# A change to a kernel

A Trainium2 kernel in raw Bass. Each change is traced through the code before it is run; then its result is given, and at the end why.

## The inputs

From the reference program:

~~~python
kernel_name = 'mk_decoder_postln_d2_seqx_r8_577a51'
~~~

The reference program's inputs, by name, type and shape:

~~~text
x: float32 [8, 256, 128]
ctx_1024: float32 [8, 512, 128]
L0_attn_ln_att_g: float32 [128]
L0_attn_ln_att_b: float32 [128]
L0_attn_ln_ffn_g: float32 [128]
L0_attn_ln_ffn_b: float32 [128]
L0_attn_att_time_decay: float32 [128]
L0_attn_att_time_first: float32 [128]
L0_attn_att_mix_k: float32 [128]
L0_attn_att_mix_v: float32 [128]
L0_attn_att_mix_r: float32 [128]
L0_attn_att_wk: float32 [128, 128]
L0_attn_att_wv: float32 [128, 128]
L0_attn_att_wr: float32 [128, 128]
L0_attn_att_wo: float32 [128, 128]
L0_attn_ffn_mix_k: float32 [128]
L0_attn_ffn_mix_r: float32 [128]
L0_attn_ffn_wk: float32 [128, 512]
L0_attn_ffn_wv: float32 [512, 128]
L0_attn_ffn_wr: float32 [128, 128]
L0_xattn_q_w: float32 [128, 128]
L0_xattn_k_w: float32 [128, 128]
L0_xattn_norm_w: float32 [128]
L0_xattn_gate_w: float32 [128, 128]
L0_xattn_gate_b: float32 [128]
L0_ffn_Wr: float32 [8, 128]
L0_ffn_W1: float32 [8, 128, 512]
L0_ffn_b1: float32 [8, 512]
L0_ffn_Wo: float32 [512, 128]
L0_ffn_bo: float32 [128]
L0_ffn_gamma: float32 [128]
L0_ffn_beta: float32 [128]
L1_attn_W_attn: float32 [128, 384]
L1_attn_b_attn: float32 [384]
L1_attn_W_proj: float32 [128, 128]
L1_attn_b_proj: float32 [128]
L1_xattn_Wq: float32 [1024, 128]
L1_xattn_bq: float32 [1024]
L1_xattn_Wk: float32 [1024, 128]
L1_xattn_bk: float32 [1024]
L1_xattn_Wv: float32 [1024, 128]
L1_xattn_bv: float32 [1024]
L1_xattn_Wo: float32 [128, 1024]
L1_ffn_Wr: float32 [128, 8]
L1_ffn_br: float32 [8]
L1_ffn_W1: float32 [8, 128, 512]
L1_ffn_b1: float32 [8, 512]
L1_ffn_W2: float32 [8, 512, 128]
L1_ffn_b2: float32 [8, 128]
~~~

## The kernel

This version passes the check below. Parts that the changes do not touch are left out, as marked.

~~~python
from contextlib import ExitStack
import concourse.bass as bass
from concourse import mybir
F32 = mybir.dt.float32
BF16 = mybir.dt.bfloat16
U32 = mybir.dt.uint32
ALU = mybir.AluOpType
ACT = mybir.ActivationFunctionType
AX = mybir.AxisListType
P = 128
D = 128
BATCH, SEQ, CTX = 8, 256, 512
GROUP = 2
ITERS = BATCH // GROUP
TOK = GROUP * SEQ
TT = TOK // P
QT = SEQ // P
KT = CTX // P
CT = GROUP * KT
LIN = 512
HT = LIN // P
E = 8
# ... lines 23 to 26 left out
PAIRS = XH // 2
# ... lines 28 to 37 left out
R_B2 = R_B1 + E * HT
# ... lines 39 to 52 left out
):
    with ExitStack() as stack:
        def sb(name, shape, dt=F32):
            return stack.enter_context(nc.sbuf_tensor(name, shape, dt))
        def semaphore(name):
# ... lines 58 to 60 left out
        fwv = sb("fwv", [P, HT, D])
# ... lines 62 to 68 left out
        b1a = sb("b1a", [E, LIN])
        wo0 = sb("wo0", [P, HT, D])
        wattn = sb("wattn", [P, 3 * D])
        wproj = sb("wproj", [P, D])
        xwT = sb("xwT", [P, 4, PAIRS, D])
        wr1 = sb("wr1", [P, E])
        w1b = sb("w1b", [P, E, LIN])
        w2b = sb("w2b", [P, E, HT, D])
# ... lines 77 to 84 left out
        ident = sb("ident", [P, P])
# ... lines 86 to 88 left out
        before = sb("before", [P, P], BF16)
# ... lines 90 to 127 left out
        XT = sb("XT", [P, TOK])
        ctx = sb("ctx", [P, CT, D])
        ctxT = sb("ctxT", [P, CT * P])
# ... lines 131 to 137 left out
        big = sb("big", [P, HT, TOK])
        big2 = sb("big2", [P, HT, TOK])
# ... lines 140 to 146 left out
        prob = att_c(2, CTX + SEQ)
        probT = att_c(2, CTX + SEQ)
# ... lines 149 to 156 left out
        ohT = sb("ohT", [E, TOK])
# ... lines 158 to 171 left out
        wq_s, wk_s = sb("wq_s", [P, D]), sb("wk_s", [P, D])
        cprob, cprobT = cross_c(2, CTX), cross_c(2, CTX)
# ... lines 174 to 188 left out
        hid = mix_c(2, HT, GROUP * CAP)
# ... lines 190 to 200 left out
        ps = stack.enter_context(nc.psum_tensor("ps", [P, 8, 512], F32))
        def bank(i):
            return ps[:, i, :]
# ... lines 204 to 213 left out
        x_loaded, ctx_loaded, out_stored = (semaphore(n) for n in ("x_loaded", "ctx_loaded", "out_stored"))
# ... lines 215 to 225 left out
        LAYERS = 6
        layer_done = semaphore("layer_done")
        xT_ps, xT_ready = semaphore("xT_ps"), semaphore("xT_ready")
        ctxT_ps, ctxT_ready = semaphore("ctxT_ps"), semaphore("ctxT_ready")
# ... lines 230 to 245 left out
        staged = semaphore("staged")
        q_ps, k_ps, vx_ps = semaphore("q_ps"), semaphore("k_ps"), semaphore("vx_ps")
# ... lines 248 to 264 left out
        loads = [
            (qw[:, :], q_w), (kw[:, :], k_w), (gw_raw[:, :], gate_w),
            (wr0_raw[:, :], m0_wr), (b1a[:, :], m0_b1), (wo0[:, :, :], half(m0_wo, D)),
# ... lines 268 to 279 left out
        rec_loads += [
# ... lines 281 to 284 left out
            (col_rows[R_B1:R_B1 + E * HT, :], m1_b1.rearrange("e (h p) -> (e h) p", p=P)),
# ... lines 286 to 297 left out
        for w in range(4):
            for g in range(0, PAIRS, 4):
                weight_turns.append(([xw_raw[:, w, g + i, :] for i in range(4)], xwT[:, w, g:g + 4, :]))
# ... lines 301 to 308 left out
        def at(view, it):
            if isinstance(it, int):
                return view[it, :, :, :]
            return view[bass.ds(it, 1), :, :, :].squeeze(0)
        block = stack.enter_context(nc.Block())
        @block.sync
        def _(sp):
            def load_x(it):
                sp.dma_start(X0[:, :, :], at(x_v, it)).then_inc(x_loaded, 16)
            def load_ctx(it):
                sp.dma_start(ctx[:, :, :], at(ctx_v, it)).then_inc(ctx_loaded, 16)
            def store(it):
                sp.wait_ge(layer_done, it * LAYERS + LAYERS)
# ... lines 322 to 328 left out
            with sp.Fori(0, ITERS - 1) as it:
                sp.wait_ge(layer_done, it * LAYERS + 1)
# ... lines 331 to 337 left out
        def _(pe):
            def turn(src, b):
                for t in range(TT):
                    last = pe.transpose(ps[:, b, t * P:(t + 1) * P], src[:, t, :], ident[:, :])
                return last
            def turn_x(it, n, layers):
                pe.wait_ge(layer_done, it * LAYERS + layers)
                turn(X, 0).then_inc(xT_ps, 1)
                pe.wait_ge(xT_ready, it * 5 + n)
            def token_major(b, lhs, w, row=None):
                for t in range(TT):
                    o = ps[:, b, t * D:(t + 1) * D]
                    if row is not None:
                        pe.matmul(o, ones[0:1, :], row, start=True, stop=False)
                    last = pe.matmul(o, lhs[:, t * P:(t + 1) * P], w, start=row is None, stop=True)
                return last
            def set_up(n):
                if n >= SETUP_BANKS:
                    pe.wait_ge(wT_sb, n - SETUP_BANKS + 1)
                b, i = n % SETUP_BANKS, n - N_TURNS
                if n < N_TURNS:
                    for g, src in enumerate(weight_turns[n][0]):
                        k = src.shape[0]
                        last = pe.transpose(ps[:, b, g * P:g * P + k], src, ident[0:k, 0:k])
                elif i == 0:
                    last = pe.matmul(ps[:, b, 0:D], qw[:, :], kw[:, :], start=True, stop=True)
                else:
                    last = pe.matmul(ps[:, b, 0:D], ones[0:1, :], row_of((V_GAMMA, V_BETA, V_NORMW, V_BO)[i - 1]),
                                     start=True, stop=True)
                last.then_inc(wT_ps, 1)
# ... lines 368 to 373 stand in the diff
            def rec_project(n):
                for i, (z, w, b) in enumerate(((zk, wk, 6), (zv, wv, 7), (zr, wr, 5))):
                    pe.wait_ge(mix_ready, n * 5 + i + 1)
                    pe.matmul(bank(b), w[:, :], z[:, :, :], start=True, stop=True).then_inc(kvr_ps, 1)
            def rec_attend(n):
                pe.wait_ge(wkv_ready, n + 1)
                token_major(6, rec[:, :, :].rearrange("p b s -> p (b s)"), wo[:, :]).then_inc(att_ps, 1)
            def rec_feed(n):
                pe.wait_ge(mix_ready, n * 5 + 4)
                for h, b in enumerate((6, 7, 5, 6)):
                    if h == 3:
                        pe.wait_ge(kf_relu, n * HT + 1)
                    pe.matmul(bank(b), fwk[:, h * P:(h + 1) * P], zk[:, :, :], start=True, stop=True)\
                        .then_inc(kf_ps, 1)
                pe.wait_ge(mix_ready, n * 5 + 5)
                pe.wait_ge(kf_relu, n * HT + 2)
                token_major(7, zr[:, :, :].rearrange("p b s -> p (b s)"), fwr[:, :]).then_inc(rf_ps, 1)
                pe.wait_ge(kf_ready, n * HT + HT)
                for t in range(TT):
                    for h in range(HT):
                        last = pe.matmul(ps[:, 5, t * D:(t + 1) * D], big2[:, h, t * P:(t + 1) * P],
                                         fwv[:, h, :], start=(h == 0), stop=(h == HT - 1))
                last.then_inc(ffn_ps, 1)
            def first_recurrent(n):
                rec_turn(n, 1)
                rec_project(n)
                pe.wait_ge(weights_loaded, 16 * len(loads))
                for i in range(1, N_SETUP):
# ... lines 402 to 416 stand in the diff
                pe.wait_ge(nT_ready, it + 1)
                pe.matmul(bank(3), qk_fold[:, :], nT[:, :], start=True, stop=True).then_inc(qp_ps, 1)
                pe.wait_ge(ctxT_ready, it * 2 + 2)
                pe.wait_ge(qp_ready, it + 1)
                def logits(t):
                    b, tq, base = t // QT, t % QT, 2 * (t % 2)
                    nk = (tq + 1) * P
                    q = qpT[:, t * P:(t + 1) * P]
                    pe.matmul(bank(base), q, ctxT[:, b * CTX:(b + 1) * CTX], start=True, stop=True)
                    k0 = b * SEQ + nk - P
                    if tq:
                        pe.matmul(ps[:, base + 1, 0:nk - P], q, nT[:, b * SEQ:k0], start=True, stop=True)
                    pe.matmul(ps[:, base + 1, nk - P:nk], ident_bf[:, :], causal[:, :], start=True, stop=False)
                    pe.matmul(ps[:, base + 1, nk - P:nk], q, nT[:, k0:k0 + P], start=False, stop=True)\
                        .then_inc(lg_ps, 1)
                def turn_probs(t):
                    pe.wait_ge(lg_exp, it * TT + t + 1)
                    for k in range(KT + t % QT + 1):
                        last = pe.transpose(psf[:, 4 * 512 + k * P:4 * 512 + (k + 1) * P],
                                            prob[:, t % 2, k * P:(k + 1) * P], ident[:, :])
                    last.then_inc(pT_ps, 1)
                def values(t):
# ... lines 439 to 442 left out
                    n = KT + tq + 1
                    for k in range(n):
                        v = ctx[:, b * KT + k, :] if k < KT else nTok[:, b * QT + k - KT, :]
# ... lines 446 to 450 left out
                token_major(7, XT, gwT[:, :], row_of(V_GATEB)).then_inc(gate_ps, 1)
                for t in range(TT):
                    turn_probs(t)
                    if t + 2 < TT:
                        logits(t + 2)
                    last = values(t)
                last.then_inc(av_ps, 1)
            def mixture_top1(it):
                turn_x(it, 2, 2)
                for t in range(TT):
                    last = pe.matmul(ps[:, 1, t * E:(t + 1) * E], XT[:, t * P:(t + 1) * P], wr0T[:, :],
                                     start=True, stop=True)
                last.then_inc(route_ps, 1)
                pe.wait_ge(onehot_ready, it + 1)
                for t in range(TT):
                    last = pe.transpose(ps[0:E, 2, t * P:(t + 1) * P], onehot[:, t, :], ident[:, :])
                last.then_inc(ohT_ps, 1)
                def pick_rows(e):
                    pe.matmul(bank(3 + e % 2), pick[:, e, :], ohT_bf[:, :], start=True, stop=True)\
                        .then_inc(pick_ps, 1)
                acc = (5, 6, 7, 0)
                pe.wait_ge(ohT_ready, it * 2 + 1)
# ... lines 473 to 487 stand in the diff
                for t in range(TT):
                    o = ps[:, 1, t * D:(t + 1) * D]
# ... lines 490 to 495 stand in the diff
                pe.matmul(bank(2), wattn[:, D:2 * D], XT[:, :], start=True, stop=True).then_inc(qkv_ps, 1)
                token_major(3, XT, wattn[:, 2 * D:3 * D], row_of(V_BV)).then_inc(qkv_ps, 1)
                for b in range(GROUP):
                    o = ps[0:CB, 4, b * D:(b + 1) * D]
                    pe.matmul(o, ones[0:1, 0:CB], row_of(V_BV), start=True, stop=False)
                    last = pe.matmul(o, XT[:, b * SEQ + P - CB:b * SEQ + P], wattn[:, 2 * D:3 * D],
                                     start=False, stop=True)
                last.then_inc(qkv_ps, 1)
                def scores(hh, u):
                    pe.wait_ge(qm_ready, it * NH + 2 * hh + u + 1)
                    for b in range(GROUP):
                        o = 2 * u + b
                        for tq in range(QT):
                            c = tq * KW
                            k0 = b * SEQ + tq * (SEQ - KW)
                            pe.matmul(ps[:, o, c:c + KW], ident_bf[:, :], sparse[:, c:c + KW], start=True, stop=False)
                            last = pe.matmul(ps[:, o, c:c + KW], qm[:, u, b * SEQ + tq * P:b * SEQ + (tq + 1) * P],
                                             kT[:, k0:k0 + KW], start=False, stop=True)
                    last.then_inc(s_ps, 1)
                def turn_probs(hh, u):
                    pe.wait_ge(s_exp, it * NH + 2 * hh + u + 1)
                    pe.wait_ge(so_ready, it * NH + 2 * hh + u + 1)
                    for t in range(TT):
                        lo = 0 if t % QT == 0 else CB
                        pe.transpose(ps[:, 4 + u, t * P:(t + 1) * P], SP_[:, u, t, lo:lo + P], ident[:, :])
                    for b in range(GROUP):
                        last = pe.transpose(ps[0:CB, 6 + u, b * P:(b + 1) * P], SP_[:, u, b * QT + 1, 0:CB], ident[:, :])
                    last.then_inc(sT_ps, 1)
                def values(hh, u):
# ... lines 525 to 527 left out
                    for t in range(TT):
                        c = GROUP * P + t * HD
                        first = t % QT == 0
                        last = pe.matmul(ps[:, 6 + u, c:c + HD], spT[:, u, t * P:(t + 1) * P],
                                         V[:, t, bass.ds(h * HD, HD)], start=True, stop=first)
                        if not first:
                            last = pe.matmul(ps[:, 6 + u, c:c + HD], spTs[:, u, t // QT, :],
                                             Vs[:, t // QT, bass.ds(h * HD, HD)], start=False, stop=True)
                    last.then_inc(so_ps, 1)
                def two_heads(hh, more):
                    turn_probs(hh, 0)
                    if more:
                        scores(hh + 1, 0)
                    turn_probs(hh, 1)
                    values(hh, 0)
                    if more:
                        scores(hh + 1, 1)
                    values(hh, 1)
                pe.wait_ge(qk_ready, it * 2 + 2)
                pe.wait_ge(v_ready, it * 2 + 2)
                scores(0, 0)
                scores(0, 1)
                with pe.Fori(0, NH // 2 - 1) as hh:
                    two_heads(hh, True)
                two_heads(NH // 2 - 1, False)
                pe.wait_ge(so_ready, it * NH + NH + 2)
# ... lines 554 to 573 stand in the diff
                        pe.wait_ge(q_ready, it * PAIRS + j + 1)
                        pe.wait_ge(k_ready, it * (2 * PAIRS) + 2 * j + 1)
                    if s == QT:
                        pe.wait_ge(k_ready, it * (2 * PAIRS) + 2 * j + 2)
                    r = slice(h * DK, (h + 1) * DK)
                    pe.matmul(bank(s % 2), QTs[r, u, t * P:(t + 1) * P],
                              KTs[r, u, (t // QT) * CTX:(t // QT + 1) * CTX], start=True, stop=True).then_inc(c_ps, 1)
                def turn_probs(j, s):
                    pe.wait_ge(c_exp, it * (NS * PAIRS) + j * NS + s + 1)
                    for k in range(KT):
                        last = pe.transpose(ps[:, 2 + s % 2, k * P:(k + 1) * P], cprob[:, s % 2, k * P:(k + 1) * P],
                                            ident[:, :])
                    last.then_inc(cT_ps, 1)
                def values(j, u, s):
                    h, t = s // TT, s % TT
                    if s == 0:
                        pe.wait_ge(vx_ready, it * (2 * PAIRS) + 2 * j + 2)
                    pe.wait_ge((cT_even, cT_odd)[s % 2], it * (NS * PAIRS // 2) + j * (NS // 2) + s // 2 + 1)
                    o = ps[:, 4 + u, t * P + h * DK:t * P + (h + 1) * DK]
                    for k in range(KT):
                        last = pe.matmul(o, cprobT[:, s % 2, k * P:(k + 1) * P],
                                         Vx[u][:, (t // QT) * KT + k, h * DK:(h + 1) * DK],
                                         start=(k == 0), stop=(k == KT - 1))
                    return last
                def turn_context(j):
                    pe.wait_ge(o_ready, it * PAIRS + j + 1)
                    turn(Cx, 6).then_inc(ctT_ps, 1)
                def project_out(j, b):
                    pe.wait_ge(ctT_ready, it * PAIRS + j + 1)
                    for t in range(TT):
                        last = pe.matmul(ps[:, b, t * D:(t + 1) * D], CTs[:, t * P:(t + 1) * P],
                                         xwT[:, 3, bass.ds(j, 1), :], start=True, stop=True)
                    last.then_inc(wo_ps, 1)
# ... lines 607 to 613 stand in the diff
                        pe.wait_ge(q_ready, it * PAIRS + j + 2)
                        project_k(7, 0)
                    if s == 3 and not first:
                        project_out(j - 1, 6)
                    if s == 4 and more:
                        pe.wait_ge(k_ready, it * (2 * PAIRS) + 2 * j + 3)
                        project_k(7, 1)
                    if s == 5 and more:
                        pe.wait_ge(wo_added, it * (PAIRS + 1) + j + 1)
                        project_v(j + 1, 6, 0)
                    if s == 6 and more:
                        pe.wait_ge(k_ready, it * (2 * PAIRS) + 2 * j + 4)
                        project_v(j + 1, 7, 1)
                def pair(j, u, first=False, more=True):
                    for s in range(NS):
                        turn_probs(j, s)
                        if s >= 1:
                            values(j, u, s - 1)
                        if s + 2 < NS:
                            scores(j, u, s + 2)
                        elif more:
# ... lines 635 to 645 stand in the diff
                with pe.Fori(0, PAIRS // 2 - 1) as jj:
                    pair(2 * jj + 1, 1)
                    pair(2 * jj + 2, 0)
                pair(PAIRS - 1, 1, more=False)
                turn_context(PAIRS - 1)
                project_out(PAIRS - 1, 7)
            def mixture_top2(it, more=True):
                turn_x(it, 5, 5)
                for t in range(TT):
                    o = ps[:, 1, t * E:(t + 1) * E]
                    pe.matmul(o, ones[0:1, :], rows[0:1, V_BR:V_BR + E], start=True, stop=False)
                    last = pe.matmul(o, XT[:, t * P:(t + 1) * P], wr1[:, :], start=False, stop=True)
                last.then_inc(r1_ps, 1)
                if more:
                    rec_turn(it + 1, 1)
                pe.wait_ge(two_hot, it + 1)
                for t in range(TT):
                    o = ps[:, 2, t * E:(t + 1) * E]
                    if t % QT:
                        pe.matmul(o, ones_bf[:, :], A_bf[:, t - 1, :], start=True, stop=False)
                    last = pe.matmul(o, before[:, :], A_bf[:, t, :], start=(t % QT == 0), stop=True)
                last.then_inc(pos_ps, 1)
# ... lines 668 to 675 left out
                for t in range(TT):
                    for k in range(SB):
                        n = min(P, SLOTS - k * P)
                        last = pe.transpose(ps[0:n, k, t * P:(t + 1) * P], comb[:, t, k * P:k * P + n], ident[:, :])
                last.then_inc(combT_ps, 1)
                if more:
                    rec_project(it + 1)
                pe.wait_ge(xb_ready, it * GROUP + GROUP)
                pe.wait_ge(combT_ready, it + 1)
                W = GROUP * CAP
                def up(e):
                    for h in range(HT):
                        last = pe.matmul(ps[:, e % 2, h * W:(h + 1) * W], w1b[:, e, h * P:(h + 1) * P],
                                         xb[:, :, e * CAP:(e + 1) * CAP], start=True, stop=True)
                    last.then_inc(hid_ps, 1)
                def down(e):
                    pe.wait_ge(hid_ready, it * E + e + 1)
                    if e >= 2:
                        pe.wait_ge(y_ready, it * E + e - 1)
                    for h in range(HT):
                        last = pe.matmul(ps[:, 2 + e % 2, 0:W], w2b[:, e, h, :], hid[:, e % 2, h, :],
                                         start=(h == 0), stop=(h == HT - 1))
                    last.then_inc(y_ps, 1)
                up(0)
                for e in range(E):
# ... lines 701 to 706 stand in the diff
                        n = min(P, SLOTS - k * P)
                        last = pe.transpose(ps[0:n, b, k * D:(k + 1) * D], yT[:, b, k * P:k * P + n], ident[:, :])
                    last.then_inc(ysl_ps, 1)
                for t in range(TT):
                    if t % QT == 0:
                        pe.wait_ge(ysl_ready, it * GROUP + t // QT + 1)
                    for k in range(SB):
                        n = min(P, SLOTS - k * P)
                        last = pe.matmul(ps[:, 4, t * D:(t + 1) * D], combT[0:n, k, t * P:(t + 1) * P],
# ... lines 716 to 722 stand in the diff
                memory(it)
                mixture_top1(it)
                sparse_attention(it)
                cross_attention(it)
                mixture_top2(it, more)
            first_recurrent(0)
            with pe.Fori(0, ITERS - 1) as it:
                group(it)
            group(ITERS - 1, more=False)
        @block.scalar
        def _(act):
            def copy(dst, src):
                return act.activation(dst, src, ACT.Copy)
            def set_up(n):
                act.wait_ge(wT_ps, n + 1)
                b = n % SETUP_BANKS
                if n >= N_TURNS:
                    dst, src = (qk_fold, gamma_bc, beta_bc, normw_bc, bo_bc)[n - N_TURNS][:, :], ps[:, b, 0:D]
                else:
                    srcs, dst = weight_turns[n]
                    src = tiles(b) if len(srcs) == 4 else ps[:, b, 0:srcs[0].shape[0]]
                copy(dst, src).then_inc(wT_sb, 1)
            set_up(0)
            act.wait_ge(wT_sb, 1)
            act.activation(decay_e[:, :], col(R_DECAY), ACT.Exp).then_inc(cols_ready, 1)
            act.wait_ge(cols_ready, 5)
# ... lines 749 to 754 stand in the diff
                    .then_inc(hT_ready, 1)
            def rec_projected(n):
                for i, (dst, b) in enumerate(((kS, 6), (vS, 7))):
                    act.wait_ge(kvr_ps, n * 3 + i + 1)
                    copy(dst[:, :, :], seqs(b)).then_inc(kvr_ready, 1)
            def rec_exp(n, i):
                act.wait_ge(wkv_arg, n * 4 + i + 1)
                act.activation(ex[i][:, :, :], ex[i][:, :, :], ACT.Exp).then_inc(wkv_exp, 1)
            def rec_receptance(n):
                act.wait_ge(kvr_ps, n * 3 + 3)
                act.activation(rS[:, :, :], seqs(5), ACT.Sigmoid).then_inc(kvr_ready, 1)
            def rec_rectify(n):
                for h, b in enumerate((6, 7, 5, 6)):
                    act.wait_ge(kf_ps, n * HT + h + 1)
                    act.activation(big[:, h, :], bank(b), ACT.Relu).then_inc(kf_relu, 1)
                act.wait_ge(rf_ps, n + 1)
                act.activation(rf[:, :, :], tiles(7), ACT.Sigmoid).then_inc(rf_ready, 1)
            def first_recurrent(n):
                rec_turned(n, 1, R_LNG, R_LNB)
                rec_projected(n)
                for i in range(4):
                    rec_exp(n, i)
# ... lines 777 to 782 stand in the diff
                act.wait_ge(layer_done, it * LAYERS + 1)
                for t in range(TT):
                    if t:
                        act.drain()
# ... lines 787 to 795 stand in the diff
                act.wait_ge(qp_ps, it + 1)
                act.activation(qpT[:, :], bank(3), ACT.Copy, scale=float(D) ** -0.5).then_inc(qp_ready, 1)
                def exps(t):
                    n = CTX + (t % QT + 1) * P
                    act.wait_ge(lg_max, it * TT + t + 1)
                    lo = 2 * (t % 2) * 512
                    act.activation(prob[:, t % 2, 0:n], psf[:, lo:lo + n], ACT.Exp, bias=nmax[:, t:t + 1],
                                   accum_out=rsum[:, 0, t:t + 1]).then_inc(lg_exp, 1)
                exps(0)
                exps(1)
                for t in range(TT):
                    n = CTX + (t % QT + 1) * P
                    act.wait_ge(pT_ps, it * TT + t + 1)
                    copy(probT[:, 0, 0:n], psf[:, 4 * 512:4 * 512 + n]).then_inc(pT_ready, 1)
                    if t + 2 < TT:
                        exps(t + 2)
                act.wait_ge(gate_ps, it + 1)
                act.activation(alpha[:, :, :], tiles(7), ACT.Sigmoid).then_inc(alpha_ready, 1)
            def mixture_top1(it):
                x_turned(it, 2)
                act.wait_ge(ohT_ps, it + 1)
                copy(ohT_bf[:, :], ps[0:E, 2, :]).then_inc(ohT_ready, 1)
                copy(ohT[:, :], ps[0:E, 2, :]).then_inc(ohT_ready, 1)
                for h, b in enumerate((5, 6, 7, 0)):
                    act.wait_ge(pre_ps, it * HT + h + 1)
                    act.activation(big[:, h, :], bank(b), ACT.Gelu).then_inc(inter_ready, 1)
            def sparse_attention(it):
                x_turned(it, 3)
                act.wait_ge(qkv_ps, it * 4 + 1)
                act.activation(qT[:, :], bank(1), ACT.Identity, bias=battq_scaled[:, 0:1], scale=float(HD) ** -0.5)\
                    .then_inc(qk_ready, 1)
                act.wait_ge(qkv_ps, it * 4 + 2)
                act.activation(kT[:, :], bank(2), ACT.Identity, bias=col(R_BATT + 1)).then_inc(qk_ready, 1)
                act.wait_ge(qkv_ps, it * 4 + 3)
                copy(V[:, :, :], tiles(3)).then_inc(v_ready, 1)
                act.wait_ge(qkv_ps, it * 4 + 4)
                copy(Vs[:, :, :], ps[0:CB, 4, 0:GROUP * D].rearrange("p (b d) -> p b d", b=GROUP))\
                    .then_inc(v_ready, 1)
                def exps(hh, u):
                    act.wait_ge(s_max, it * NH + 2 * hh + u + 1)
                    for t in range(TT):
                        c = (t % QT) * KW
                        last = act.activation(SP_[:, u, t, :], ps[:, 2 * u + t // QT, c:c + KW], ACT.Exp,
                                              bias=snm[:, u, t:t + 1], accum_out=srs[:, u, t:t + 1])
                    last.then_inc(s_exp, 1)
                def turned(hh, u):
                    act.wait_ge(sT_ps, it * NH + 2 * hh + u + 1)
                    copy(spT[:, u, :], bank(4 + u)).then_inc(sT_ready, 1)
                exps(0, 0)
                exps(0, 1)
                with act.Fori(0, NH // 2 - 1) as hh:
                    turned(hh, 0)
                    turned(hh, 1)
                    exps(hh + 1, 0)
                    exps(hh + 1, 1)
                turned(NH // 2 - 1, 0)
                turned(NH // 2 - 1, 1)
# ... lines 853 to 859 stand in the diff
                    act.activation(QTs[:, u, :], bank(b), ACT.Identity, bias=bq_scaled[:, bass.ds(j, 1)],
                                   scale=float(DK) ** -0.5).then_inc(q_ready, 1)
                def keys(j, u, b, seq):
                    if seq == 0 or isinstance(j, int):
                        act.wait_ge(k_ps, it * (2 * PAIRS) + 2 * j + seq + 1)
                    act.wait_ge(cols_ready, 5)
                    act.activation(KTs[:, u, seq * CTX:(seq + 1) * CTX], bank(b), ACT.Identity,
                                   bias=cols[:, bass.ds(R_BK + j, 1)]).then_inc(k_ready, 1)
                def exps(j, u, s):
                    act.wait_ge(c_max, it * (NS * PAIRS) + j * NS + s + 1)
                    act.activation(cprob[:, s % 2, :], bank(s % 2), ACT.Exp, bias=nmax[:, s:s + 1],
                                   accum_out=rsum[:, u, s:s + 1]).then_inc(c_exp, 1)
                def context(j):
                    act.wait_ge(ctT_ps, it * PAIRS + j + 1)
                    act.wait_ge(cols_ready, 5)
                    act.activation(CTs[:, :], bank(6), ACT.Identity, bias=cols[:, bass.ds(R_BV + j, 1)])\
                        .then_inc(ctT_ready, 1)
                def pair(j, u, first=False, more=True):
                    for s in range(NS):
                        if s + 1 < NS:
                            exps(j, u, s + 1)
                        elif more:
                            exps(j + 1, 1 - u, 0)
                        if s % 2:
                            act.wait_ge(cT_ps, it * (NS * PAIRS) + j * NS + s + 1)
                            copy(cprobT[:, 1, :], bank(3)).then_inc(cT_odd, 1)
                        if s == 1 and more:
                            queries(j + 1, 1 - u, 7)
                        if s == 2 and not first:
                            context(j - 1)
                        if s == 3 and more:
# ... lines 891 to 899 stand in the diff
                    pair(2 * jj + 1, 1)
                    pair(2 * jj + 2, 0)
                pair(PAIRS - 1, 1, more=False)
                context(PAIRS - 1)
            def mixture_top2(it, more=True):
                x_turned(it, 5)
                if more:
                    rec_turned(it + 1, 1, R_LNG, R_LNB)
                act.wait_ge(e1_arg, it + 1)
                act.activation(ex1[:, :, :], ex1[:, :, :], ACT.Exp).then_inc(e1_exp, 1)
                for b in range(GROUP):
                    act.wait_ge(xb_ps, it * GROUP + b + 1)
                    copy(xb[:, b, :], ps[:, 3 + b, 0:SLOTS]).then_inc(xb_ready, 1)
                act.wait_ge(combT_ps, it + 1)
                for k in range(SB):
                    n = min(P, SLOTS - k * P)
                    last = copy(combT[0:n, k, :], ps[0:n, k, :])
                last.then_inc(combT_ready, 1)
                if more:
                    rec_projected(it + 1)
                W = GROUP * CAP
                def relu(e):
                    act.wait_ge(hid_ps, it * E + e + 1)
                    for h in range(HT):
                        last = act.activation(hid[:, e % 2, h, :], ps[:, e % 2, h * W:(h + 1) * W], ACT.Relu,
                                              bias=col(R_B1 + e * HT + h))
                    last.then_inc(hid_ready, 1)
                relu(0)
                for e in range(E):
                    if e + 1 < E:
                        relu(e + 1)
                    if more and e < 4:
                        rec_exp(it + 1, e)
                    if more and e == 4:
                        rec_receptance(it + 1)
                    act.wait_ge(y_ps, it * E + e + 1)
                    act.activation(yT[:, :, e * CAP:(e + 1) * CAP],
                                   ps[:, 2 + e % 2, 0:W].rearrange("p (b c) -> p b c", b=GROUP),
                                   ACT.Identity, bias=col(R_B2 + e)).then_inc(y_ready, 1)
                for b in range(GROUP):
                    act.wait_ge(ysl_ps, it * GROUP + b + 1)
                    for k in range(SB):
                        n = min(P, SLOTS - k * P)
# ... lines 943 to 948 stand in the diff
                memory(it)
                mixture_top1(it)
                sparse_attention(it)
                cross_attention(it)
                mixture_top2(it, more)
            first_recurrent(0)
            with act.Fori(0, ITERS - 1) as it:
                group(it)
            group(ITERS - 1, more=False)
        @block.gpsimd
        def _(pool):
            pool.memset(ident[:, :], 0.0)
            pool.memset(causal_f[:, :], 0.0)
            pool.memset(sparse_f[:, :, :], 0.0)
            pool.memset(before_f[:, :], 1.0)
            pool.memset(ones_bf[:, :], 1.0)
            pool.memset(ones[:, :], 1.0)
            pool.memset(pick_f[:, :, :], 0.0)
            pool.memset(head_mask[:, :], 1.0)
            pool.memset(neg_half[:, :], -0.5)
            pool.memset(eps_ln[:, :], 1e-5)
            pool.memset(eps_rms[:, :], 1e-6)
# ... lines 971 to 977 left out
            select(ident[:, :], ALU.not_equal, 1.0, 0, [[-1, P]], 1)
# ... lines 979 to 986 left out
            for dst, src in ((ident_bf, ident), (causal, causal_f), (before, before_f), (iota_e, iota_ei),
# ... lines 988 to 1009 left out
                pool.drain()
                pool.tensor_tensor(t_num[:, :, :], t_num[:, :, :], bv_[:, :, :], ALU.add)
                pool.drain()
                pool.wait_ge(kvr_ready, n * 3 + 3)
                pool.tensor_tensor(t_num[:, :, :], t_num[:, :, :], rS[:, :, :], ALU.mult).then_inc(tnum_ready, 1)
            variance = mv[:, :, 1:2].rearrange("p t o -> p (t o)")
            def stage(it, j):
                pool.tensor_copy(wq_s[:, :], xwT[:, 0, bass.ds(j, 1), :])
                pool.tensor_copy(wk_s[:, :], xwT[:, 1, bass.ds(j, 1), :])
                pool.drain().then_inc(staged, 1)
            def group(it, more=True):
                pool.wait_ge(ssq_ready, it + 1)
                pool.tensor_tensor(vare[:, :], ssq[:, :], eps_rms[:, :], ALU.add)
                pool.drain()
                pool.tensor_tensor(rstd[:, :], vare[:, :], neg_half[:, :], ALU.pow).then_inc(rms_ready, 1)
                pool.wait_ge(nhat_ready, it + 1)
                for t in range(TT):
                    last = pool.tensor_tensor(nTok[:, t, :], NHAT[:, t, :], normw_bc[:, :], ALU.mult)
                last.then_inc(ntok_ready, 1)
                rstd_of(it, 1, eps_ln)
                rstd_of(it, 2, eps_post)
                rstd_of(it, 3, eps_ln)
                stage(it, 0)
                rstd_of(it, 4, eps_ln)
                with pool.Fori(0, PAIRS - 1) as j:
                    pool.wait_ge(k_ps, it * (2 * PAIRS) + 2 * j + 2)
                    stage(it, j + 1)
                rstd_of(it, 5, eps_ln)
                if more:
                    rec_rstd(it + 1, 1)
                    rec_numerator(it + 1)
                    rec_rstd(it + 1, 2)
                rstd_of(it, 6, eps_ln)
                if more:
                    rec_rstd(it + 1, 3)
            rec_rstd(0, 1)
            rec_numerator(0)
            rec_rstd(0, 2)
            pool.wait_ge(wT_sb, N_SETUP)
            rec_rstd(0, 3)
            with pool.Fori(0, ITERS - 1) as it:
                group(it)
            group(ITERS - 1, more=False)
        @block.vector
        def _(dve):
            def moments(src):
                for t in range(TT):
                    dve.bn_stats(bn[:, t, :], src[:, t, :])
                dve.drain()
                for t in range(TT):
# ... lines 1060 to 1146 left out
            def rec_feed(n):
                dve.wait_ge(hT_ready, n * 2 + 2)
                token_shift(((zk, R_FMK), (zr, R_FMR)))
                for h in range(HT):
                    dve.wait_ge(kf_relu, n * HT + h + 1)
# ... lines 1152 to 1159 left out
                rec_norm(n, 3, rf, X).then_inc(layer_done, 1)
# ... lines 1161 to 1167 left out
            def memory(it):
# ... lines 1169 to 1172 left out
                for t in range(TT):
                    n, lo = CTX + (t % QT + 1) * P, 2 * (t % 2) * 512
# ... lines 1175 to 1192 left out
                layer_norm(it, 1, Y, X).then_inc(layer_done, 1)
            def mixture_top1(it):
# ... lines 1195 to 1209 left out
                for e in range(E):
                    dve.wait_ge(pick_ps, it * E + e + 1)
                    dve.tensor_tensor(XE[:, e % 2, :], XT[:, :], bank(3 + e % 2), ALU.mult).then_inc(xe_ready, 1)
# ... lines 1213 to 1230 left out
                layer_norm(it, 3, Y, X).then_inc(layer_done, 1)
            def sparse_attention(it):
                def mask_head(hh, u):
                    dve.tensor_scalar(qm[:, u, :], qT[:, :], head_mask[:, bass.ds(2 * hh + u, 1)], None, ALU.mult)\
# ... lines 1235 to 1245 left out
                def normalise(hh, u):
                    dve.wait_ge(so_ps, it * NH + 2 * hh + u + 1)
                    c = GROUP * P
                    dve.tensor_tensor(O[:, :, bass.ds((2 * hh + u) * HD, HD)],
# ... lines 1250 to 1278 left out
                layer_norm(it, 4, Y, X).then_inc(layer_done, 1)
            def cross_attention(it):
                def context_values(j, u, b, seq):
                    dve.wait_ge(vx_ps, it * (2 * PAIRS) + 2 * j + seq + 1)
                    dve.tensor_copy(Vx[u][:, seq * KT:(seq + 1) * KT, :], tiles(b)).then_inc(vx_ready, 1)
                def row_max(j, s):
                    dve.wait_ge(c_ps, it * (NS * PAIRS) + j * NS + s + 1)
                    dve.tensor_reduce(nmax[:, s:s + 1], bank(s % 2), AX.X, ALU.max, negate=True)\
                        .then_inc(c_max, 1)
                def turned(j, s):
                    dve.wait_ge(cT_ps, it * (NS * PAIRS) + j * NS + s + 1)
                    dve.tensor_copy(cprobT[:, 0, :], bank(2)).then_inc(cT_even, 1)
# ... lines 1291 to 1333 left out
                layer_norm(it, 5, X1, X).then_inc(layer_done, 1)
            def mixture_top2(it, more=True):
# ... lines 1336 to 1387 left out
                layer_norm(it, 6, Y, Y).then_inc(layer_done, 1)
# ... lines 1389 to 1426 left out
~~~

## The check

Each version is built for the chip and then run in the instruction-level simulator with its race detector on. The run must end, and the outputs must be finite and agree with the reference within bounds. A version can fail by a data race, a semaphore race, a deadlock, NaN or inf, wrong values, a read of memory that it has not written, or a refusal by the build. The simulator fills memory that was never written with NaN and refuses most reads of bytes that still belong to an earlier tile.

## Change 1, to the kernel above

~~~diff
--- before.py
+++ after.py
@@ -368,6 +368,12 @@
             pe.wait_ge(consts_ready, 1)
             pe.wait_ge(rec_loaded, 16 * len(rec_loads))
             set_up(0)
+            def turn_ctx(n):
+                pe.wait_ge(ctx_loaded, n * 16 + 16)
+                for g in range(2):
+                    for i in range(4):
+                        last = pe.transpose(ps[:, 2 + g, i * P:(i + 1) * P], ctx[:, 4 * g + i, :], ident[:, :])
+                    last.then_inc(ctxT_ps, 1)
             def rec_turn(n, k):
                 pe.wait_ge(xhat_ready, n * 2 + k)
                 turn(NHAT, 5).then_inc(hT_ps, 1)
@@ -402,15 +408,10 @@
                     set_up(i)
                 pe.wait_ge(wT_sb, N_SETUP)
                 rec_attend(n)
+                turn_ctx(n)
                 rec_turn(n, 2)
                 rec_feed(n)
             def memory(it):
-                pe.wait_ge(layer_done, it * LAYERS + 1)
-                pe.wait_ge(ctx_loaded, it * 16 + 16)
-                for g in range(2):
-                    for i in range(4):
-                        last = pe.transpose(ps[:, 6 + g, i * P:(i + 1) * P], ctx[:, 4 * g + i, :], ident[:, :])
-                    last.then_inc(ctxT_ps, 1)
                 turn_x(it, 1, 1)
                 pe.wait_ge(nhat_ready, it + 1)
                 turn(NHAT, 1).then_inc(nT_ps, 1)
@@ -473,15 +474,15 @@
                 pick_rows(0)
                 pick_rows(1)
                 pe.wait_ge(ohT_ready, it * 2 + 2)
-                for h in range(HT):
-                    pe.matmul(bank(acc[h]), b1a[:, h * P:(h + 1) * P], ohT[:, :], start=True, stop=False)
                 for e in range(E):
                     pe.wait_ge(xe_ready, it * E + e + 1)
                     for h in range(HT):
                         last = pe.matmul(bank(acc[h]), w1a[:, e, h * P:(h + 1) * P], XE[:, e % 2, :],
-                                         start=False, stop=(e == E - 1))
+                                         start=(e == 0), stop=(e == E - 1))
                         if e == E - 1:
                             last.then_inc(pre_ps, 1)
+                    if 1 <= e <= HT:
+                        pe.matmul(bank(acc[e - 1]), b1a[:, (e - 1) * P:e * P], ohT[:, :], start=False, stop=False)
                     if e + 2 < E:
                         pick_rows(e + 2)
                 pe.wait_ge(inter_ready, it * HT + HT)
@@ -490,6 +491,18 @@
                     for h in range(HT):
                         last = pe.matmul(o, big[:, h, t * P:(t + 1) * P], wo0[:, h, :], start=(h == 0), stop=(h == HT - 1))
                 last.then_inc(moe_ps, 1)
+            def project_q(it, j, b):
+                pe.wait_ge(staged, it * PAIRS + j + 1)
+                pe.matmul(bank(b), wq_s[:, :], XT[:, :], start=True, stop=True).then_inc(q_ps, 1)
+            def project_k(b, seq):
+                pe.matmul(bank(b), wk_s[:, :], ctxT[:, seq * CTX:(seq + 1) * CTX], start=True, stop=True)\
+                    .then_inc(k_ps, 1)
+            def project_v(j, b, seq):
+                for k in range(KT):
+                    c = seq * KT + k
+                    last = pe.matmul(ps[:, b, k * P:(k + 1) * P], ctxT[:, c * P:(c + 1) * P],
+                                     xwT[:, 2, bass.ds(j, 1), :], start=True, stop=True)
+                last.then_inc(vx_ps, 1)
             def sparse_attention(it):
                 turn_x(it, 3, 3)
                 pe.matmul(bank(1), wattn[:, 0:D], XT[:, :], start=True, stop=True).then_inc(qkv_ps, 1)
@@ -554,20 +567,13 @@
                 turn(O, 0).then_inc(oT_ps, 1)
                 pe.wait_ge(oT_ready, it + 1)
                 token_major(1, OT, wproj[:, :], row_of(V_BPROJ)).then_inc(proj_ps, 1)
+                pe.wait_ge(staged, it * PAIRS + 1)
+                project_k(6, 0)
+                project_k(3, 1)
+                project_v(0, 4, 0)
+                project_v(0, 5, 1)
             def cross_attention(it):
                 turn_x(it, 4, 4)
-                def project_q(j, b):
-                    pe.wait_ge(staged, it * PAIRS + j + 1)
-                    pe.matmul(bank(b), wq_s[:, :], XT[:, :], start=True, stop=True).then_inc(q_ps, 1)
-                def project_k(b, seq):
-                    pe.matmul(bank(b), wk_s[:, :], ctxT[:, seq * CTX:(seq + 1) * CTX], start=True, stop=True)\
-                        .then_inc(k_ps, 1)
-                def project_v(j, b, seq):
-                    for k in range(KT):
-                        c = seq * KT + k
-                        last = pe.matmul(ps[:, b, k * P:(k + 1) * P], ctxT[:, c * P:(c + 1) * P],
-                                         xwT[:, 2, bass.ds(j, 1), :], start=True, stop=True)
-                    last.then_inc(vx_ps, 1)
                 def scores(j, u, s):
                     h, t = s // TT, s % TT
                     if s == 0:
@@ -607,7 +613,7 @@
                 def between_steps(j, s, first, more):
                     if s == 0 and more:
                         pe.wait_ge(vx_ready, it * (2 * PAIRS) + 2 * j + 2)
-                        project_q(j + 1, 7)
+                        project_q(it, j + 1, 7)
                     if s == 1 and not first:
                         turn_context(j - 1)
                     if s == 2 and more:
@@ -635,11 +641,7 @@
                             scores(j + 1, 1 - u, s + 2 - NS)
                         between_steps(j, s, first, more)
                     values(j, u, NS - 1).then_inc(o_ps, 1)
-                project_q(0, 7)
-                project_k(6, 0)
-                project_k(3, 1)
-                project_v(0, 4, 0)
-                project_v(0, 5, 1)
+                project_q(it, 0, 7)
                 scores(0, 0, 0)
                 scores(0, 0, 1)
                 pair(0, 0, first=True)
@@ -701,6 +703,8 @@
                     if e + 1 < E:
                         up(e + 1)
                     down(e)
+                if more:
+                    rec_attend(it + 1)
                 pe.wait_ge(y_ready, it * E + E)
                 for b in range(GROUP):
                     for k in range(SB):
@@ -716,7 +720,7 @@
                                          ySl[0:n, t // QT, k, :], start=(k == 0), stop=(k == SB - 1))
                 last.then_inc(comb_ps, 1)
                 if more:
-                    rec_attend(it + 1)
+                    turn_ctx(it + 1)
                     rec_turn(it + 1, 2)
                     rec_feed(it + 1)
             def group(it, more=True):
@@ -749,6 +753,10 @@
             def x_turned(it, n):
                 act.wait_ge(xT_ps, it * 5 + n)
                 copy(XT[:, :], bank(0)).then_inc(xT_ready, 1)
+            def ctx_turned(n):
+                for g in range(2):
+                    act.wait_ge(ctxT_ps, n * 2 + g + 1)
+                    copy(ctxT[:, g * 512:(g + 1) * 512], bank(2 + g)).then_inc(ctxT_ready, 1)
             def rec_turned(n, k, scale, shift):
                 act.wait_ge(hT_ps, n * 2 + k)
                 act.activation(hT[:, :, 1:SEQ + 1], seqs(5), ACT.Identity, bias=col(shift), scale=col(scale))\
@@ -777,6 +785,7 @@
                 rec_receptance(n)
                 for i in range(1, N_SETUP):
                     set_up(i)
+                ctx_turned(n)
                 rec_turned(n, 2, R_FLNG, R_FLNB)
                 rec_rectify(n)
             def memory(it):
@@ -787,9 +796,6 @@
                     last = act.activation(junk[:, :], X[:, t, :], ACT.Square, scale=float(D) ** -0.5,
                                           accum_out=ssq[:, t:t + 1])
                 last.then_inc(ssq_ready, 1)
-                for g in range(2):
-                    act.wait_ge(ctxT_ps, it * 2 + g + 1)
-                    copy(ctxT[:, g * 512:(g + 1) * 512], bank(6 + g)).then_inc(ctxT_ready, 1)
                 x_turned(it, 1)
                 act.wait_ge(nT_ps, it + 1)
                 act.activation(nT[:, :], bank(1), ACT.Identity, scale=col(R_NORMW)).then_inc(nT_ready, 1)
@@ -853,7 +859,6 @@
                 act.wait_ge(oT_ps, it + 1)
                 copy(OT[:, :], bank(0)).then_inc(oT_ready, 1)
             def cross_attention(it):
-                x_turned(it, 4)
                 def queries(j, u, b):
                     act.wait_ge(q_ps, it * PAIRS + j + 1)
                     act.wait_ge(cols_ready, 5)
@@ -891,9 +896,10 @@
                             keys(j + 1, 1 - u, 7, 0)
                         if s == 5 and more:
                             keys(j + 1, 1 - u, 7, 1)
-                queries(0, 0, 7)
                 keys(0, 0, 6, 0)
                 keys(0, 0, 3, 1)
+                x_turned(it, 4)
+                queries(0, 0, 7)
                 exps(0, 0, 0)
                 pair(0, 0, first=True)
                 with act.Fori(0, PAIRS // 2 - 1) as jj:
@@ -943,6 +949,7 @@
                         last = copy(ySl[0:n, b, k, :], ps[0:n, b, k * D:(k + 1) * D])
                     last.then_inc(ysl_ready, 1)
                 if more:
+                    ctx_turned(it + 1)
                     rec_turned(it + 1, 2, R_FLNG, R_FLNB)
                     rec_rectify(it + 1)
             def group(it, more=True):
~~~

### Trace

Step 1. The diff in order.
- PE: new `turn_ctx(n)` waits `ctx_loaded`, transposes ctx into banks 2 and 3, increments `ctxT_ps` twice.
- PE `first_recurrent`: `turn_ctx(n)` after `rec_attend(n)`. `memory` loses its ctx turn (banks 6, 7) and one `layer_done` wait.
- PE `mixture_top1`: the b1a matmuls move from the front of banks 5, 6, 7, 0 into e = 1..4; `start` moves to e == 0.
- PE: `project_q/k/v` are hoisted. `project_k` (banks 6, 3) and `project_v` (4, 5) of pair 0 move to the end of `sparse_attention`. `project_q(it, 0, 7)` stays in `cross_attention`.
- PE `mixture_top2`: `rec_attend(it + 1)` moves ahead of the ysl turns; `turn_ctx(it + 1)` follows the comb matmuls.
- ACT: `ctx_turned` from banks 2 and 3, in `first_recurrent` and at the end of `mixture_top2`; in cross attention `keys` come before `x_turned(it, 4)` and `queries`.
- Pool, DVE and SP are unchanged.

Step 2. ctx turn, first trip. Are banks 2 and 3 free? The setup banks are copied out by ACT, and PE has passed `pe.wait_ge(wT_sb, N_SETUP)`. `turn_ctx(0)` waits 16, then gives `ctxT_ps` 1 and 2; ACT waits 1 and 2 after its last `set_up`. The queues agree in order.

Step 3. ctx turn, n = it + 1. Banks 2 and 3 last held expert outputs, and `pe.wait_ge(y_ready, it * E + E)` precedes. The ysl turns use banks 0 and 1, comb uses 4. For n = 1, ACT waits 3 and 4, and PE has made 2 + 2. ctxT's old readers, the k and v projections of cross attention, sit earlier on PE; the Trainium skill says matmuls complete in program order, so `ctxT_ps` covers them. The n values are 0, 1, 2, 3 for ITERS = 4. The SP lines gating `load_ctx` are left out.

Step 4. In `memory`, `bank(3)` is written by the qp matmul before the `ctxT_ready` wait. Could ACT still be reading bank 3? PE has waited `nT_ready`, whose activation follows `ctx_turned` on ACT's strict FIFO, so that read is over. The logits on bank 2 come after `ctxT_ready >= it * 2 + 2`. The removed `layer_done` wait is repeated inside `turn_x(it, 1, 1)`.

Step 5. b1a accumulation. e = 0 writes each whole bank with start=True, over all 128 partitions and 512 columns. e = 1 adds slice 0 to bank 5, e = 2 slice 1 to bank 6, e = 3 slice 2 to bank 7, e = 4 slice 3 to bank 0. Each bias is added once, before the e = 7 stop. `ohT_ready` at it * 2 + 2 is waited before the loop. `pick_rows(e + 2)` still follows the matmuls that read `XE[:, e % 2]`, so reuse of XE is unchanged.

Step 6. `rec_attend(it + 1)` earlier. It waits `wkv_ready`, which needs the ACT exps at e < 4 and the receptance at e = 4. These need only `up`, `down` and the rec projections, all already issued on PE. Bank 6 held k, copied to kS before the wkv chain. The DVE order that produces `wkv_ready` is left out, so a wait there on `comb_ps` cannot be excluded, but nothing printed shows one.

Step 7. Projections at the end of sparse attention. PE has waited `so_ready` at it * NH + NH + 2, after the last heads, so banks 3 to 6 look drained; the exact normalise increments are left out. wk_s must hold pair 0: `pe.wait_ge(staged, it * PAIRS + 1)` supplies that. Pool runs `stage(it, 0)` after `rstd_of(it, 3, eps_ln)`, before `rstd_of(it, 4, eps_ln)`, so no cycle arises.

Step 8. Who overwrites the staged weights? `stage(it, j)` writes both `wq_s` and `wk_s`. Pool's loop is:
`pool.wait_ge(k_ps, it * (2 * PAIRS) + 2 * j + 2)` then `stage(it, j + 1)`.
For it = 0, j = 0 it needs k_ps >= 2. Before the change PE issued `project_q(0, 7)`, then `project_k(6, 0)`, then `project_k(3, 1)`, so k_ps = 2 meant that the q matmul had finished reading `wq_s`.
Now both `project_k` calls run at the end of sparse attention, so k_ps reaches 2 there. `project_q(0, 0, 7)` comes only after `turn_x(it, 4, 4)`, which waits `layer_done` 4, four transposes and the ACT copy to XT.

Step 9. Does another wait hold Pool back? Between `stage(it, 0)` and the loop stands `rstd_of(it, 4, eps_ln)`. By its place it serves `layer_norm(it, 4, Y, X)`, the norm whose end gives `layer_done` 4. Pool's rstd is an input to that norm, so it finishes before `layer_done` 4. Nothing there waits for `q_ps`. Pool then passes k_ps >= 2 and issues `tensor_copy(wq_s, xwT[:, 0, 1])` while DVE is still finishing the norm and PE has not turned X.

Step 10. Does PE guard its side? `project_q` waits `staged >= it * PAIRS + 1`, a lower bound already met by stage 0; reaching it * PAIRS + 2 does not stop it. So Pool's write of wq_s and PE's read of wq_s in `project_q(it, 0, 7)` have no order in either direction. Timing favours the write coming first, which would use pair 1's query weights for pair 0. The same happens for it = 1, 2, 3.

Step 11. Later pairs: `project_q(j + 1)` is at s == 0 and `project_k` of that pair at s == 2 and s == 4, so q again precedes k, and k_ps 2j + 4 covers the q read. Only pair 0 is exposed. `wk_s` stays covered for all pairs.

Step 12. ACT order in cross attention. keys wait k_ps 1 and 2, already produced in sparse attention; then `x_turned(it, 4)` and `queries` on bank 7 match PE's later order. No cycle.

Step 13. Weighing. The ctx move, the bias move and the earlier attend look ordered on the printed lines. Pool's staging of pair 1 relied on k_ps also standing for the q projection, and the move of `project_k` ahead of `project_q` breaks that. The access pair is unordered in the first group already, so the race detector should report wq_s before any output can be compared. Wrong values would be the secondary effect. The forecast is a data race on `wq_s`.

Verdict before the run: it fails with a data race (chance of passing: 4 in 100).

### Result

The version failed with a data race.

~~~text
RaceCondition: Single-core race (core 0)
READ(wq_s) without proper synchronization with prior op WRITE(wq_s) which is Pool instruction #62, but this READ is only synchronized with Pool instructions through #61.
Prior Instruction I-4057 :  PL TensorCopy out=[dt.float32@wq_s_set:[[128, 128], [1, 128]]] in=[dt.float32@xwT_set:R[Pool_tmp_4064][[4096, 128], [1, 128]]] 
Current Instruction I-752 :  PE Matmult wait:S[staged]>=R[PE_tmp_408] out=[dt.float32@ps_set+3584:[[4096, 128], [1, 512]]] in=[dt.float32@XT_set:[[512, 128], [1, 512]], dt.float32@wq_s_set:[[128, 128], [1, 128]]] start_tensor_calc=True stop_tensor_calc=True tile_size=(128, 128) tile_position=(0, 0)  update:S[q_ps]++1
~~~

## Trying a fix

Steps 8 to 10 found this. The message's `TensorCopy` I-4057, Pool #62, is the write of `wq_s` in `stage`; I-752 is the read in `project_q`, synchronized with Pool only through #61. Pool must wait for `q_ps` too.

~~~diff
--- before.py
+++ after.py
@@ -1041,4 +1041,5 @@
                 with pool.Fori(0, PAIRS - 1) as j:
                     pool.wait_ge(k_ps, it * (2 * PAIRS) + 2 * j + 2)
+                    pool.wait_ge(q_ps, it * PAIRS + j + 1)
                     stage(it, j + 1)
                 rstd_of(it, 5, eps_ln)
~~~

The added count is met only when pair j's query matmul has read `wq_s`; `k_ps` still guards `wk_s`. No cycle shows: `rstd_of(it, 4, eps_ln)` runs before the loop, and `project_q` for pair j needs only `stage(it, j)`. The next `q_ps` increment needs the following stage, so it comes after the wait. The left-out SP and DVE lines could still hide a second fault in the moved context turn or attend. Chance of passing: 85 in 100.

The patched version passed the check.

The run confirms the cause and the added wait, in the simulator only; the patched version was not run on a chip. The patch cures the fault and keeps the whole change. It gives up one overlap: `wk_s` could be restaged before the q read. No other printed place needs the added wait. The forecast's "needs only `stage(it, j)`" is false: pair 0 also waits in `turn_x(it, 4, 4)`, later pairs for `vx_ready`.

## Why change 1 failed

The deciding rule comes from the code's wait values: a wait covers a read only if the count it asks for is made after that read. `k_ps` does not count the q matmul. Before the change PE issued `project_q(0, 7)` ahead of both `project_k` calls, and matmuls complete in program order, so `k_ps` covered it. On a chip the engines run independently, so pair 0 could use pair 1's query weights (not run).

The trace in hindsight. The forecast was right, by the right cause. Steps 8 to 10 decided it, and step 11 holds when recounted: for later pairs q at s == 0 still precedes k at s == 2 and s == 4. Steps 3, 6, 7 and 9 rested partly on left-out lines: the `load_ctx` gating, the order behind `wkv_ready`, the normalise increments, and what `rstd_of` waits for. The patched version's pass settles the doubts of steps 3, 6 and 7 for the simulator only. Step 9's is answered by the reported race, since a pass with the added wait says nothing about what `rstd_of` waits for. Step 3's list of the readers of `ctxT` is incomplete: the `logits` matmuls in `memory` read it too, and they also sit earlier on PE. Step 6's "need only" is too strong: `rec_exp` also waits for `wkv_arg`, whose producer is not printed.

To carry over. When an instruction that increments a semaphore is moved ahead of a read on its engine, check whether another engine's wait on that semaphore was also what kept its write of the buffer behind the read.
